# A change to a kernel

A Trainium2 kernel in raw Bass. Each change is traced through the code before it is run; then its result is given, and at the end why.

## The inputs

The reference program's inputs, by name, type and shape:

~~~text
x: float32 [4, 2048, 512]
ctx_1024: float32 [4, 77, 512]
g_xattn: float32 [1]
g_ffn: float32 [1]
L0_ffn_W: float32 [512, 512]
L0_ffn_b: float32 [512]
L0_ffn_lora_down: float32 [4, 100]
L0_ffn_lora_up: float32 [50, 4]
L0_ffn_down_aux: float32 [100, 512]
L0_ffn_up_aux: float32 [512, 50]
~~~

## The kernel

This version passes the check below.

~~~python
from contextlib import ExitStack
import concourse.bass as bass
from concourse import mybir
F32 = mybir.dt.float32
F32R = mybir.dt.float32r
ALU = mybir.AluOpType
ACT = mybir.ActivationFunctionType
AX = mybir.AxisListType
P = 128
EPS = 1e-5
XRING = 8
UNIT = 2
ORING = 4
def build_kernel(nc, x, ctx_in, W, b_gates, low_in, low_out, out):
    B, S, D = x.shape
    V = ctx_in.shape[1]
    RANK = low_in.shape[1] - D
    U = low_out.shape[0]
    KC = D // P
    TB = S // P
    T = B * TB
    HB = XRING
    STATS, ROWS, CENTRE, TURN, PRODUCT, TAKE, SWITCH = HB, HB + 1, HB + 2, HB + 3, HB + 4, HB + 5, 2 * HB - 1
    H = D // 2
    VP = V + 1
    CUT = V - 32
    K2 = V + CUT
    assert TB == 2 * HB and 2 * K2 >= 3 * V and K2 <= P and D == 512
    x_units = x.rearrange("b (u p n) d -> (b u) p n d", p=P, n=UNIT)
    out_units = out.rearrange("b (u p n) d -> (b u) p n d", p=P, n=UNIT)
    with ExitStack() as stack:
        def sb(name, shape, dt=F32):
            return stack.enter_context(nc.sbuf_tensor(name, shape, dt))
        def ps(name, shape, dt=F32):
            return stack.enter_context(nc.psum_tensor(name, shape, dt))
        def sem(name):
            return stack.enter_context(nc.semaphore(name))
        ident = sb("ident", [P, P])
        b_row = sb("b_row", [P, D + 2])
        tg = sb("tg", [P, 2])
        half_neg = sb("half_neg", [P, 1])
        eps = sb("eps", [P, 1])
        bias_g = sb("bias_g", [P, D])
        low_in_sb = sb("low_in_sb", [low_in.shape[0], RANK + D])
        low_out_sb = sb("low_out_sb", [U, RANK + D])
        up_t_sb = sb("up_t_sb", [RANK, D])
        dn_sb = sb("dn_sb", [RANK, D])
        dn_bn = sb("dn_bn", [RANK, 6])
        dn_mv = sb("dn_mv", [RANK, 2])
        w_rows = sb("w_rows", [P, KC, D])
        w_cent = sb("w_cent", [P, KC, D])
        w_bn = sb("w_bn", [P, KC, 6])
        w_mv = sb("w_mv", [P, KC, 2])
        wc = sb("wc", [P, KC, 2, D + VP], F32R)
        c_rows = sb("c_rows", [V, D])
        c_bn = sb("c_bn", [V, 6])
        c_mv = sb("c_mv", [V, 2])
        c_cent = sb("c_cent", [V, D])
        ct = sb("ct", [P, 2, KC, V], F32R)
        v_hi = sb("v_hi", [V, 2 * D], F32R)
        v_lo = sb("v_lo", [V, 2 * D], F32R)
        stacks = sb("stacks", [K2, 2, 2, 2 * D], F32R)
        x_sb = sb("x_sb", [P, XRING, D])
        xT = sb("xT", [P, 2, 2, KC, P], F32R)
        bn = sb("bn", [P, 2, 6])
        mv = sb("mv", [P, 4, 2])
        var_eps = sb("var_eps", [P, 4])
        rstd = sb("rstd", [P, 4])
        s_max = sb("s_max", [P, 2])
        neg_max = sb("neg_max", [P, 2])
        expd = sb("expd", [P, 2, V])
        e_sum = sb("e_sum", [P, 2])
        e_inv = sb("e_inv", [P, 2])
        p_ext = sb("p_ext", [P, 4 * V])
        pT = sb("pT", [K2, 2, P], F32R)
        x1 = sb("x1", [P, 2, D])
        x1_sum = sb("x1_sum", [P, 2])
        x1_nmean = sb("x1_nmean", [P, 2])
        squares = sb("squares", [P, D])
        x1_var = sb("x1_var", [P, 4])
        var1_eps = sb("var1_eps", [P, 4])
        rstd1 = sb("rstd1", [P, 4])
        y_sb = sb("y_sb", [P, 4, D])
        x1_bias = sb("x1_bias", [P, 4, D])
        o_sb = sb("o_sb", [P, ORING, D])
        y_ps = ps("y_ps", [P, 2, 2, D])
        a_ps = ps("a_ps", [P, D])
        xt_ps = ps("xt_ps", [P, 2, KC, P])
        c_ps = ps("c_ps", [P, D])
        ct_ps = c_ps[:, 0:KC * V].rearrange("p (c v) -> p c v", c=KC)
        def scores(j):
            return y_ps[:, j, 1, H:H + V]
        def p_transposed(j):
            return y_ps[0:K2, j, 0, H:D].rearrange("p (s r) -> p s r", s=2)
        def w_bank(c):
            return y_ps[:, c // 2, c % 2, :]
        ld_x = [sem(f"ld_x{i}") for i in range(XRING // UNIT)]
        st_o = [sem(f"st_o{i}") for i in range(ORING // UNIT)]
        ld_w = [sem(f"ld_w{i}") for i in range(2)]
        ld_b, ld_low, ld_ctx = (sem(n) for n in ("ld_b", "ld_low", "ld_ctx"))
        zeroed, ident_ok, tg_ok, biasg_ok = (sem(n) for n in ("zeroed", "ident_ok", "tg_ok", "biasg_ok"))
        low_mm, dn_own, dn_ok, up_ok = (sem(n) for n in ("low_mm", "dn_own", "dn_ok", "up_ok"))
        w_own, w_centred, w_tr, w_hi_ok, w_lo_ok = (sem(n) for n in ("w_own", "w_centred", "w_tr", "w_hi_ok", "w_lo_ok"))
        c_own, c_centred, c_tr, ct_hi_ok, ct_lo_ok = (sem(n) for n in ("c_own", "c_centred", "c_tr", "ct_hi_ok", "ct_lo_ok"))
        c_cols, cw_mm, v_hi_ok, v_lo_ok = (sem(n) for n in ("c_cols", "cw_mm", "v_hi_ok", "v_lo_ok"))
        stacked = [sem(f"stacked{i}") for i in range(2)]
        xt_ready, xh_ready, xl_ready, x_done = (sem(n) for n in ("xt_ready", "xh_ready", "xl_ready", "x_done"))
        bn_ok, mv_ready, rs_own, rstd_ready = (sem(n) for n in ("bn_ok", "mv_ready", "rs_own", "rstd_ready"))
        max_own, nmax_ready, exp_done, inv_own, hi_own, p_ready = (
            sem(n) for n in ("max_own", "nmax_ready", "exp_done", "inv_own", "hi_own", "p_ready"))
        s_ready, pt_ready, pT_ready, a_ready, y_ready, y_right_ok, y_left_ok = (
            sem(n) for n in ("s_ready", "pt_ready", "pT_ready", "a_ready", "y_ready", "y_right_ok", "y_left_ok"))
        x1_ready, nmean_ready, var1_ready, x1b_ready, rs1_own, rstd1_ready, out_ready = (
            sem(n) for n in ("x1_ready", "nmean_ready", "var1_ready", "x1b_ready", "rs1_own", "rstd1_ready", "out_ready"))
        def all_tiles(eng, step, prep):
            for k in range(-2, HB):
                step(k, k)
            with eng.Fori(0, B - 1) as n:
                for k in range(HB, 2 * HB):
                    step(n * TB + k, k)
                    prep(n + 1, k)
                for k in range(2 * HB, 3 * HB):
                    step(n * TB + k, k)
            for k in range(HB, 2 * HB + 1):
                step((B - 1) * TB + k, k)
        def real(t):
            return not isinstance(t, int) or 0 <= t < T
        def first(t, n):
            return isinstance(t, int) and t < n
        def x_landed(eng, t, k):
            eng.wait_ge(ld_x[k % XRING // UNIT], 16 * (unit_turn(t, k, XRING) + 1))
        def unit_turn(t, k, ring):
            return t // ring if isinstance(t, int) else (t - k % ring) // ring
        block = stack.enter_context(nc.Block())
        @block.sync
        def _(sp):
            def ready(v):
                return v if isinstance(v, int) else sp.snap(v)
            def load_x(u, slot):
                sp.dma_start(x_sb[:, UNIT * slot:UNIT * slot + UNIT, :],
                             x_units[bass.ds(u, 1)].rearrange("o p n d -> p (o n) d")).then_inc(ld_x[slot], 16)
            def load_ctx(n):
                sp.dma_start(c_rows[:, :], ctx_in[bass.ds(n, 1)].rearrange("o v d -> (o v) d")).then_inc(ld_ctx, 16)
            def stack_rows(n, part):
                if isinstance(n, int):
                    sp.wait_ge(zeroed, 1)
                else:
                    sp.wait_ge(y_ready, TB * n - (HB if part == 0 else 0))
                sp.wait_ge(v_hi_ok, 2 * n + 2)
                sp.wait_ge(v_lo_ok, 2 * n + 2)
                hi, lo, to = v_hi[:, :].bitcast(F32), v_lo[:, :].bitcast(F32), stacks[:, part, :, :].bitcast(F32)
                for rows, source in ((to[0:V, 0, :], lo), (to[V:K2, 0, :], hi[0:CUT, :]),
                                     (to[0:V - CUT, 1, :], hi[CUT:V, :]), (to[V - CUT:2 * V - CUT, 1, :], hi)):
                    sp.dma_start(rows, source).then_inc(stacked[part], 16)
            def unit(u, k, load):
                o, i = k % (ORING // UNIT), k % (XRING // UNIT)
                u = ready(u)
                u_load = ready(u + XRING // UNIT) if load else None
                sp.wait_ge(out_ready, UNIT * u + UNIT)
                sp.dma_start(out_units[bass.ds(u, 1)].rearrange("o p n d -> p (o n) d"),
                             o_sb[:, UNIT * o:UNIT * o + UNIT, :]).then_inc(st_o[o], 16)
                if load:
                    load_x(u_load, i)
            sp.dma_start(low_in_sb[:, :], low_in).then_inc(ld_low, 16)
            sp.dma_start(low_out_sb[:, :], low_out).then_inc(ld_low, 16)
            load_x(0, 0)
            for u in range(1, XRING // UNIT):
                load_x(u, u)
            for part in range(2):
                stack_rows(0, part)
            NU = TB // UNIT
            with sp.Fori(0, B - 1) as n:
                for k in range(NU):
                    if k == 1:
                        n_load = ready(n + 1)
                        sp.wait_ge(v_lo_ok, 2 * n + 2)
                        load_ctx(n_load)
                    if k >= NU - 2:
                        stack_rows(n + 1, k - (NU - 2))
                    unit(n * NU + k, k, True)
            for k in range(NU):
                unit((B - 1) * NU + k, k, k < NU - XRING // UNIT)
            for s in st_o:
                sp.wait_ge(s, 16 * (T // ORING))
        @block.gpsimd
        def _(pool):
            pool.memset(ident[:, :], 0.0).then_inc(ident_ok, 1)
            pool.memset(half_neg[:, :], -0.5).then_inc(ident_ok, 1)
            pool.memset(eps[:, :], EPS).then_inc(ident_ok, 1)
            pool.wait_ge(ident_ok, 3)
            pool.affine_select(out=ident[:, :], in_=ident[:, :], compare_op=ALU.not_equal, fill=1.0,
                               base=0, pattern=[[-1, P]], channel_multiplier=1).then_inc(ident_ok, 1)
            pool.memset(stacks[:, :, 1, :].bitcast(F32), 0.0).then_inc(zeroed, 1)
            pool.memset(wc[:, :, :, D + V:D + VP].bitcast(F32), 0.0).then_inc(zeroed, 1)
            def step(t, k):
                if real(t - 1):
                    j, q = (k - 1) % 2, (k - 1) % 4
                    if first(t - 1, 1):
                        pool.wait_ge(biasg_ok, 1)
                    pool.wait_ge(x1_ready, t)
                    if not first(t, 5):
                        pool.wait_ge(out_ready, t - 4)
                    pool.tensor_tensor(x1_bias[:, q, :], x1[:, j, :], bias_g[:, :], ALU.add).then_inc(x1b_ready, 1)
                    pool.wait_ge(var1_ready, t)
                    pool.tensor_tensor(var1_eps[:, q:q + 1], x1_var[:, q:q + 1], eps[:, :], ALU.add)\
                        .then_inc(rs1_own, 1)
                    pool.wait_ge(rs1_own, t)
                    pool.tensor_tensor(rstd1[:, q:q + 1], var1_eps[:, q:q + 1], half_neg[:, :], ALU.pow)\
                        .then_inc(rstd1_ready, 1)
                if real(t + 2):
                    q = (k + 2) % 4
                    pool.wait_ge(mv_ready, t + 3)
                    pool.tensor_tensor(var_eps[:, q:q + 1], mv[:, q, 1:2], eps[:, :], ALU.add).then_inc(rs_own, 1)
                    pool.wait_ge(rs_own, t + 3)
                    pool.tensor_tensor(rstd[:, q:q + 1], var_eps[:, q:q + 1], half_neg[:, :], ALU.pow)\
                        .then_inc(rstd_ready, 1)
            def prep(n, k):
                pass
            all_tiles(pool, step, prep)
        @block.scalar
        def _(act):
            for i in range(2):
                act.dma_start(w_rows[:, 2 * i:2 * i + 2, :],
                              W.rearrange("(c p) d -> p c d", p=P)[:, 2 * i:2 * i + 2, :]).then_inc(ld_w[i], 16)
            act.dma_start(b_row[:, :], b_gates.partition_broadcast(P)).then_inc(ld_b, 16)
            act.dma_start(c_rows[:, :], ctx_in[0]).then_inc(ld_ctx, 16)
            def prep(n, k):
                if k == STATS:
                    act.wait_ge(ld_ctx, 16 * n + 16)
                    if not isinstance(n, int):
                        for s in stacked:
                            act.wait_ge(s, 64 * n)
                    act.activation(v_hi[:, 0:D], c_rows[:, :], ACT.Copy, scale=tg[0:V, 0:1]).then_inc(v_hi_ok, 1)
                if k == TURN:
                    act.wait_ge(c_tr, n + 1)
                    act.activation(ct[:, 0, :, :], ct_ps, ACT.Copy).then_inc(ct_hi_ok, 1)
                if k == TAKE:
                    act.wait_ge(cw_mm, n + 1)
                    act.activation(v_hi[:, D:2 * D], c_ps[0:V, :], ACT.Copy, scale=tg[0:V, 0:1]).then_inc(v_hi_ok, 1)
            def ctx_columns(n):
                if isinstance(n, int):
                    act.wait_ge(zeroed, 2)
                else:
                    act.wait_ge(s_ready, TB * n)
                act.wait_ge(ct_lo_ok, n + 1)
                for part in range(2):
                    act.activation(wc[:, :, part, D:D + V], ct[:, part, :, :].bitcast(F32), ACT.Copy).then_inc(c_cols, 1)
            act.wait_ge(ld_b, 16)
            act.activation(tg[:, :], b_row[:, D:D + 2], ACT.Tanh).then_inc(tg_ok, 1)
            act.wait_ge(low_mm, 2)
            act.activation(up_t_sb[:, :], c_ps[0:RANK, :], ACT.Copy).then_inc(up_ok, 1)
            act.wait_ge(tg_ok, 1)
            prep(0, STATS)
            prep(0, TURN)
            ctx_columns(0)
            act.activation(bias_g[:, :], b_row[:, 0:D], ACT.Copy, scale=tg[:, 1:2]).then_inc(biasg_ok, 1)
            for c in range(KC):
                act.wait_ge(w_tr, c + 1)
                act.activation(wc[:, c, 0, 0:D], w_bank(c), ACT.Copy, scale=tg[:, 1:2]).then_inc(w_hi_ok, 1)
            def step(t, k):
                if real(t - 1):
                    act.wait_ge(pt_ready, t)
                    if not first(t, 2):
                        act.wait_ge(y_ready, t - 1)
                    act.activation(pT[:, :, :], p_transposed((k - 1) % 2), ACT.Copy).then_inc(pT_ready, 1)
                if real(t + 1):
                    j = (k + 1) % 2
                    act.wait_ge(xt_ready, t + 2)
                    if not first(t, 1):
                        act.wait_ge(x_done, t)
                    act.activation(xT[:, j, 0, :, :], xt_ps[:, j, :, :], ACT.Copy).then_inc(xh_ready, 1)
                if real(t):
                    j = k % 2
                    act.wait_ge(nmax_ready, t + 1)
                    act.activation(expd[:, j, :], scores(j), ACT.Exp, bias=neg_max[:, j:j + 1],
                                   scale=rstd[:, k % 4:k % 4 + 1], accum_out=e_sum[:, j:j + 1]).then_inc(exp_done, 1)
                if real(t - 1):
                    j, q = (k - 1) % 2, (k - 1) % 4
                    act.wait_ge(y_ready, t)
                    if not first(t, 5):
                        act.wait_ge(out_ready, t - 4)
                    act.activation(y_sb[:, q, H:D], y_ps[:, j, 1, 0:H], ACT.Copy).then_inc(y_right_ok, 1)
                    act.activation(y_sb[:, q, 0:H], y_ps[:, j, 0, 0:H], ACT.Copy).then_inc(y_left_ok, 1)
                if k == SWITCH and not isinstance(t, int):
                    ctx_columns((t - k) // TB + 1)
                if real(t - 1):
                    j, q = (k - 1) % 2, (k - 1) % 4
                    act.wait_ge(nmean_ready, t)
                    if not first(t, 2):
                        act.wait_ge(var1_ready, t - 1)
                    act.activation(squares[:, :], x1[:, j, :], ACT.Square, bias=x1_nmean[:, j:j + 1], scale=D ** -0.5,
                                   accum_out=x1_var[:, q:q + 1]).then_inc(var1_ready, 1)
                if k == 0 and isinstance(t, int):
                    prep(0, TAKE)
            all_tiles(act, step, prep)
        @block.tensor
        def _(pe):
            pe.wait_ge(ld_low, 32)
            pe.matmul(a_ps[0:RANK, :], low_in_sb[:, 0:RANK], low_in_sb[:, RANK:RANK + D], start=True, stop=True)\
                .then_inc(low_mm, 1)
            pe.matmul(c_ps[0:RANK, :], low_out_sb[:, 0:RANK], low_out_sb[:, RANK:RANK + D], start=True, stop=True)\
                .then_inc(low_mm, 1)
            def prep(n, k):
                if k == TURN:
                    pe.wait_ge(c_centred, n + 1)
                    if isinstance(n, int):
                        pe.wait_ge(up_ok, 1)
                        pe.wait_ge(ident_ok, 4)
                    else:
                        pe.wait_ge(v_lo_ok, 2 * n)
                    for c in range(KC):
                        mm = pe.transpose(ct_ps[:, c, :], c_cent[:, c * P:(c + 1) * P], ident[0:V, 0:V])
                    mm.then_inc(c_tr, 1)
                if k == PRODUCT:
                    pe.wait_ge(ct_hi_ok, n + 1)
                    pe.wait_ge(ct_lo_ok, n + 1)
                    if isinstance(n, int):
                        pe.wait_ge(w_lo_ok, KC)
                    m = 0
                    for c in range(KC):
                        for lhs, rhs in ((0, 0), (0, 1), (1, 0)):
                            mm = pe.matmul(c_ps[0:V, :], ct[:, lhs, c, :], wc[:, c, rhs, 0:D],
                                           start=(m == 0), stop=(m == 3 * KC - 1))
                            m += 1
                    mm.then_inc(cw_mm, 1)
            def x_transposes(t, k):
                x_landed(pe, t, k)
                if not first(t, 2):
                    pe.wait_ge(xl_ready, t - 1)
                for c in range(KC):
                    mm = pe.transpose(xt_ps[:, k % 2, c, :], x_sb[:, k % XRING, c * P:(c + 1) * P], ident[:, :])
                mm.then_inc(xt_ready, 1)
            def x_product(t, k, h, chunks):
                n = H if h == 0 else H + VP
                for c in chunks:
                    for part, w in ((0, 0), (0, 1), (1, 0)):
                        mm = pe.matmul(y_ps[:, k % 2, h, 0:n], xT[:, k % 2, part, c, :], wc[:, c, w, h * H:h * H + n],
                                       start=(c == 0 and part == 0 and w == 0),
                                       stop=(c == KC - 1 and part == 1), skip_group_check=True)
                if c == KC - 1:
                    mm.then_inc(s_ready if h == 1 else x_done, 1)
            def p_transposes(t, k):
                pe.wait_ge(p_ready, t + 1)
                for s in range(2):
                    mm = pe.matmul(p_transposed(k % 2)[:, s, :], p_ext[:, s * K2:(s + 1) * K2], ident[:, :],
                                   is_transpose=True, start=False, stop=True, skip_group_check=True)
                mm.then_inc(pt_ready, 1)
            def p_product(t, k):
                pe.wait_ge(pT_ready, t + 1)
                pair = k % TB // HB
                if k % HB == 0:
                    pe.wait_ge(stacked[pair], 64 * (t // TB + 1) if isinstance(t, int) else 4 * (t - k % TB + TB))
                if not first(t, 1):
                    pe.wait_ge(x1_ready, t)
                for s in range(2):
                    mm = pe.matmul(a_ps[:, :], pT[:, s, :], stacks[:, pair, s, 0:D], start=(s == 0), stop=(s == 1))
                mm.then_inc(a_ready, 1)
                for h in (1, 0):
                    for s in range(2):
                        mm = pe.matmul(y_ps[:, k % 2, h, 0:H], pT[:, s, :], stacks[:, pair, s, D + h * H:D + (h + 1) * H],
                                       start=False, stop=(s == 1), skip_group_check=True)
                mm.then_inc(y_ready, 1)
            def step(t, k):
                if first(t, 1) and real(t):
                    prep(0, PRODUCT)
                if real(t):
                    pe.wait_ge(xl_ready, t + 1)
                    if not first(t, 2):
                        pe.wait_ge(y_right_ok, t - 1)
                    if k % TB == 0:
                        pe.wait_ge(c_cols, 2 * (t // TB) + 2 if isinstance(t, int) else (t + TB) // (TB // 2))
                    x_product(t, k, 1, range(KC - 1))
                if real(t - 1):
                    p_transposes(t - 1, k - 1)
                if real(t + 1):
                    x_transposes(t + 1, k + 1)
                if real(t):
                    x_product(t, k, 1, range(KC - 1, KC))
                if real(t - 1):
                    p_product(t - 1, k - 1)
                if real(t):
                    if not first(t, 2):
                        pe.wait_ge(y_left_ok, t - 1)
                    x_product(t, k, 0, range(KC))
            pe.wait_ge(dn_ok, 1)
            pe.wait_ge(up_ok, 1)
            for c in range(KC):
                pe.matmul(w_bank(c), dn_sb[:, c * P:(c + 1) * P], up_t_sb[:, :], start=True, stop=False,
                          skip_group_check=True)
            prep(0, TURN)
            pe.wait_ge(w_centred, KC)
            for c in range(KC):
                for o in range(KC):
                    mm = pe.matmul(w_bank(c)[:, o * P:(o + 1) * P], w_cent[:, o, c * P:(c + 1) * P], ident[:, :],
                                   is_transpose=True, start=False, stop=True, skip_group_check=True)
                mm.then_inc(w_tr, 1)
            all_tiles(pe, step, prep)
        @block.vector
        def _(dve):
            dve.memset(p_ext[:, :], 0.0).then_inc(hi_own, 1)
            def prep(n, k):
                if k == STATS:
                    dve.wait_ge(ld_ctx, 16 * n + 16)
                    dve.bn_stats(c_bn[:, :], c_rows[:, :]).then_inc(c_own, 1)
                if k == ROWS:
                    dve.wait_ge(c_own, 2 * n + 1)
                    dve.wait_ge(v_hi_ok, 2 * n + 1)
                    dve.scalar_tensor_tensor(out=v_lo[:, 0:D], in0=c_rows[:, :], scalar=tg[0:V, 0:1],
                                             in1=v_hi[:, 0:D].bitcast(F32), op0=ALU.mult, op1=ALU.subtract)\
                        .then_inc(v_lo_ok, 1)
                    dve.bn_aggr(c_mv[:, :], c_bn[:, :]).then_inc(c_own, 1)
                if k == CENTRE:
                    dve.wait_ge(c_own, 2 * n + 2)
                    dve.tensor_scalar(c_cent[:, :], c_rows[:, :], c_mv[:, 0:1], None, ALU.subtract)\
                        .then_inc(c_centred, 1)
                if k == TURN:
                    dve.wait_ge(ct_hi_ok, n + 1)
                    dve.tensor_tensor(ct[:, 1, :, :], ct_ps, ct[:, 0, :, :].bitcast(F32), ALU.subtract)\
                        .then_inc(ct_lo_ok, 1)
                if k == TAKE:
                    dve.wait_ge(v_hi_ok, 2 * n + 2)
                    dve.scalar_tensor_tensor(out=v_lo[:, D:2 * D], in0=c_ps[0:V, :], scalar=tg[0:V, 0:1],
                                             in1=v_hi[:, D:2 * D].bitcast(F32), op0=ALU.mult, op1=ALU.subtract)\
                        .then_inc(v_lo_ok, 1)
            def centre_w(half):
                dve.wait_ge(ld_w[half], 16)
                mine = range(2 * half, 2 * half + 2)
                for c in mine:
                    dve.bn_stats(w_bn[:, c, :], w_rows[:, c, :]).then_inc(w_own, 1)
                for c in mine:
                    dve.wait_ge(w_own, 2 * half + c + 1)
                    dve.bn_aggr(w_mv[:, c, :], w_bn[:, c, :]).then_inc(w_own, 1)
                for c in mine:
                    dve.wait_ge(w_own, 2 * half + 2 + c + 1)
                    dve.tensor_scalar(w_cent[:, c, :], w_rows[:, c, :], w_mv[:, c, 0:1], None, ALU.subtract)\
                        .then_inc(w_centred, 1)
            centre_w(0)
            dve.wait_ge(low_mm, 1)
            dve.bn_stats(dn_bn[:, :], a_ps[0:RANK, :]).then_inc(dn_own, 1)
            dve.wait_ge(dn_own, 1)
            dve.bn_aggr(dn_mv[:, :], dn_bn[:, :]).then_inc(dn_own, 1)
            dve.wait_ge(dn_own, 2)
            dve.tensor_scalar(dn_sb[:, :], a_ps[0:RANK, :], dn_mv[:, 0:1], None, ALU.subtract).then_inc(dn_ok, 1)
            centre_w(1)
            dve.wait_ge(tg_ok, 1)
            for k in (STATS, ROWS, CENTRE, TURN):
                prep(0, k)
            for c in range(KC):
                dve.wait_ge(w_hi_ok, c + 1)
                dve.scalar_tensor_tensor(out=wc[:, c, 1, 0:D], in0=w_bank(c), scalar=tg[:, 1:2],
                                         in1=wc[:, c, 0, 0:D].bitcast(F32), op0=ALU.mult, op1=ALU.subtract)\
                    .then_inc(w_lo_ok, 1)
            p_pair = p_ext[:, :].rearrange("p (a v) -> p a v", a=2)[:, :, 0:V].bitcast(F32R)
            def output(t, k):
                q = k % 4
                dve.wait_ge(y_left_ok, t + 1)
                dve.wait_ge(rstd1_ready, t + 1)
                dve.wait_ge(x1b_ready, t + 1)
                if not first(t, ORING):
                    dve.wait_ge(st_o[q // UNIT], 16 * unit_turn(t, k, ORING))
                dve.scalar_tensor_tensor(out=o_sb[:, q, :], in0=y_sb[:, q, :], scalar=rstd1[:, q:q + 1],
                                         in1=x1_bias[:, q, :], op0=ALU.mult, op1=ALU.add).then_inc(out_ready, 1)
            def step(t, k):
                j, i = k % 2, (k - 1) % 2
                if real(t):
                    dve.wait_ge(s_ready, t + 1)
                    dve.reduce_max(s_max[:, j:j + 1], scores(j), AX.X).then_inc(max_own, 1)
                    dve.wait_ge(max_own, t + 1)
                    dve.wait_ge(rstd_ready, t + 1)
                    dve.tensor_scalar(neg_max[:, j:j + 1], s_max[:, j:j + 1], rstd[:, k % 4:k % 4 + 1], -1.0,
                                      ALU.mult, ALU.mult).then_inc(nmax_ready, 1)
                if real(t + 1):
                    dve.wait_ge(xh_ready, t + 2)
                    dve.tensor_tensor(xT[:, i, 1, :, :], xt_ps[:, i, :, :], xT[:, i, 0, :, :].bitcast(F32),
                                      ALU.subtract).then_inc(xl_ready, 1)
                if real(t):
                    dve.wait_ge(exp_done, t + 1)
                    dve.reciprocal(e_inv[:, j:j + 1], e_sum[:, j:j + 1]).then_inc(inv_own, 1)
                    dve.wait_ge(inv_own, t + 1)
                    if first(t, 1):
                        dve.wait_ge(hi_own, 1)
                    else:
                        dve.wait_ge(pt_ready, t)
                    dve.tensor_scalar(p_pair, expd[:, j:j + 1, :].to_broadcast([P, 2, V]), e_inv[:, j:j + 1], None,
                                      ALU.mult).then_inc(hi_own, 1)
                    dve.wait_ge(hi_own, t + 2)
                    dve.scalar_tensor_tensor(out=p_ext[:, V:2 * V].bitcast(F32R), in0=expd[:, j, :],
                                             scalar=e_inv[:, j:j + 1], in1=p_ext[:, 0:V],
                                             op0=ALU.mult, op1=ALU.subtract).then_inc(p_ready, 1)
                if real(t - 1):
                    dve.wait_ge(a_ready, t)
                    if not first(t, 3):
                        dve.wait_ge(var1_ready, t - 2)
                        dve.wait_ge(x1b_ready, t - 2)
                    dve.scalar_tensor_tensor(out=x1[:, i, :], in0=a_ps[:, :], scalar=1.0,
                                             in1=x_sb[:, (k - 1) % XRING, :], op0=ALU.mult, op1=ALU.add,
                                             accum_out=x1_sum[:, i:i + 1]).then_inc(x1_ready, 1)
                    dve.wait_ge(x1_ready, t)
                    dve.tensor_scalar(x1_nmean[:, i:i + 1], x1_sum[:, i:i + 1], -D ** -1.5, None, ALU.mult)\
                        .then_inc(nmean_ready, 1)
                if real(t + 2):
                    x_landed(dve, t + 2, k + 2)
                    dve.bn_stats(bn[:, j, :], x_sb[:, (k + 2) % XRING, :]).then_inc(bn_ok, 1)
                if real(t + 2):
                    dve.wait_ge(bn_ok, t + 3)
                if real(t - 2):
                    output(t - 2, k - 2)
                if real(t + 2):
                    dve.bn_aggr(mv[:, (k + 2) % 4, :], bn[:, j, :]).then_inc(mv_ready, 1)
                if first(t, 1) and real(t):
                    prep(0, TAKE)
            all_tiles(dve, step, prep)
            output(T - 1, TB - 1)
def kernel(x, ctx_1024, g_xattn, g_ffn, L0_ffn_W, L0_ffn_b, L0_ffn_lora_down, L0_ffn_lora_up,
           L0_ffn_down_aux, L0_ffn_up_aux):
    import numpy as np
    import concourse.bacc as bacc
    from concourse.bass_utils import run_bass_kernel_spmd
    nc = bacc.Bacc("TRN2", target_bir_lowering=False, num_devices=1)
    ins = {
        "x": x, "ctx": ctx_1024, "w": L0_ffn_W,
        "b_gates": np.concatenate([L0_ffn_b, g_xattn, g_ffn]),
        "low_in": np.concatenate([np.transpose(L0_ffn_lora_down), L0_ffn_down_aux], axis=1),
        "low_out": np.concatenate([L0_ffn_lora_up, np.transpose(L0_ffn_up_aux)], axis=1),
    }
    arrays, args = {}, []
    for name, a in ins.items():
        arrays[f"in_{name}"] = np.ascontiguousarray(a)
        args.append(nc.dram_tensor(f"in_{name}", arrays[f"in_{name}"].shape, mybir.dt.from_np(arrays[f"in_{name}"].dtype),
                                   kind="ExternalInput").ap())
    out = nc.dram_tensor("out", x.shape, F32, kind="ExternalOutput").ap()
    build_kernel(nc, *args, out)
    r = run_bass_kernel_spmd(nc, [arrays], core_ids=[0])
    return r.results[0]["out"]
~~~

## The check

Each version is built for the chip and then run in the instruction-level simulator with its race detector on. The run must end, and the outputs must be finite and agree with the reference within bounds. A version can fail by a data race, a semaphore race, a deadlock, NaN or inf, wrong values, a read of memory that it has not written, or a refusal by the build. The simulator fills memory that was never written with NaN and refuses most reads of bytes that still belong to an earlier tile. The race detector takes semaphore waits and drains, with what follows from them, as order. Queue order serves between TensorE's matmuls and transposes, except in the row-tile case below; on another engine it does not order a compute instruction's write after an earlier compute instruction's read, whatever the distance. It also counts as data races, when nothing orders them, two engines on one PSUM bank and 32-partition quadrant, reads included; two matmuls from different row tiles of one tiling mode into one bank and quadrant; and two Pool instructions in which different Q7 cores both read or both write the same 16 partitions, the cores being counted from each operand's start partition. A wait on an engine's compute instruction covers its earlier compute instructions. Most reads of SBUF or PSUM bytes last written under another tensor's name are refused, padding included.

## Change 1, to the kernel above

~~~diff
--- before.py
+++ after.py
@@ -14,8 +14,9 @@
 def build_kernel(nc, x, ctx_in, W, b_gates, low_in, low_out, out):
     B, S, D = x.shape
     V = ctx_in.shape[1]
-    RANK = low_in.shape[1] - D
+    LR = low_in.shape[1] - D
     U = low_out.shape[0]
+    LQ = 32
     KC = D // P
     TB = S // P
     T = B * TB
@@ -41,16 +42,17 @@
         half_neg = sb("half_neg", [P, 1])
         eps = sb("eps", [P, 1])
         bias_g = sb("bias_g", [P, D])
-        low_in_sb = sb("low_in_sb", [low_in.shape[0], RANK + D])
-        low_out_sb = sb("low_out_sb", [U, RANK + D])
-        up_t_sb = sb("up_t_sb", [RANK, D])
-        dn_sb = sb("dn_sb", [RANK, D])
-        dn_bn = sb("dn_bn", [RANK, 6])
-        dn_mv = sb("dn_mv", [RANK, 2])
+        low_in_sb = sb("low_in_sb", [low_in.shape[0], LR + D])
+        low_out_sb = sb("low_out_sb", [U, LR + D])
+        up_st = sb("up_st", [LR, D], F32R)
+        dn_st = sb("dn_st", [LR, D], F32R)
+        dn_bn = sb("dn_bn", [LR, 6])
+        dn_mv = sb("dn_mv", [LR, 2])
         w_rows = sb("w_rows", [P, KC, D])
         w_cent = sb("w_cent", [P, KC, D])
-        w_bn = sb("w_bn", [P, KC, 6])
-        w_mv = sb("w_mv", [P, KC, 2])
+        w_bn = sb("w_bn", [P, 2, 6])
+        w_mv = sb("w_mv", [P, 2, 2])
+        w_nmean = sb("w_nmean", [P, 2])
         wc = sb("wc", [P, KC, 2, D + VP], F32R)
         c_rows = sb("c_rows", [V, D])
         c_bn = sb("c_bn", [V, 6])
@@ -97,10 +99,11 @@
         ld_x = [sem(f"ld_x{i}") for i in range(XRING // UNIT)]
         st_o = [sem(f"st_o{i}") for i in range(ORING // UNIT)]
         ld_w = [sem(f"ld_w{i}") for i in range(2)]
-        ld_b, ld_low, ld_ctx = (sem(n) for n in ("ld_b", "ld_low", "ld_ctx"))
+        ld_b, ld_gates, ld_in, ld_out, ld_ctx = (sem(n) for n in ("ld_b", "ld_gates", "ld_in", "ld_out", "ld_ctx"))
         zeroed, ident_ok, tg_ok, biasg_ok = (sem(n) for n in ("zeroed", "ident_ok", "tg_ok", "biasg_ok"))
-        low_mm, dn_own, dn_ok, up_ok = (sem(n) for n in ("low_mm", "dn_own", "dn_ok", "up_ok"))
-        w_own, w_centred, w_tr, w_hi_ok, w_lo_ok = (sem(n) for n in ("w_own", "w_centred", "w_tr", "w_hi_ok", "w_lo_ok"))
+        low_mm, dn_own, dn_ok, up_hi_ok, up_ok = (sem(n) for n in ("low_mm", "dn_own", "dn_ok", "up_hi_ok", "up_ok"))
+        w_centred = [sem(f"w_centred{i}") for i in range(2)]
+        w_own, w_nmean_ok, w_tr, w_hi_ok, w_lo_ok = (sem(n) for n in ("w_own", "w_nmean_ok", "w_tr", "w_hi_ok", "w_lo_ok"))
         c_own, c_centred, c_tr, ct_hi_ok, ct_lo_ok = (sem(n) for n in ("c_own", "c_centred", "c_tr", "ct_hi_ok", "ct_lo_ok"))
         c_cols, cw_mm, v_hi_ok, v_lo_ok = (sem(n) for n in ("c_cols", "cw_mm", "v_hi_ok", "v_lo_ok"))
         stacked = [sem(f"stacked{i}") for i in range(2)]
@@ -113,7 +116,7 @@
         x1_ready, nmean_ready, var1_ready, x1b_ready, rs1_own, rstd1_ready, out_ready = (
             sem(n) for n in ("x1_ready", "nmean_ready", "var1_ready", "x1b_ready", "rs1_own", "rstd1_ready", "out_ready"))
         def all_tiles(eng, step, prep):
-            for k in range(-2, HB):
+            for k in range(0, HB):
                 step(k, k)
             with eng.Fori(0, B - 1) as n:
                 for k in range(HB, 2 * HB):
@@ -132,6 +135,9 @@
         def unit_turn(t, k, ring):
             return t // ring if isinstance(t, int) else (t - k % ring) // ring
         block = stack.enter_context(nc.Block())
+        def load_w(eng, half):
+            eng.dma_start(w_rows[:, 2 * half:2 * half + 2, :],
+                          W.rearrange("(c p) d -> p c d", p=P)[:, 2 * half:2 * half + 2, :]).then_inc(ld_w[half], 16)
         @block.sync
         def _(sp):
             def ready(v):
@@ -161,8 +167,9 @@
                              o_sb[:, UNIT * o:UNIT * o + UNIT, :]).then_inc(st_o[o], 16)
                 if load:
                     load_x(u_load, i)
-            sp.dma_start(low_in_sb[:, :], low_in).then_inc(ld_low, 16)
-            sp.dma_start(low_out_sb[:, :], low_out).then_inc(ld_low, 16)
+            sp.dma_start(low_in_sb[:, :], low_in).then_inc(ld_in, 16)
+            sp.dma_start(low_out_sb[:, :], low_out).then_inc(ld_out, 16)
+            load_w(sp, 1)
             load_x(0, 0)
             for u in range(1, XRING // UNIT):
                 load_x(u, u)
@@ -219,11 +226,10 @@
             all_tiles(pool, step, prep)
         @block.scalar
         def _(act):
-            for i in range(2):
-                act.dma_start(w_rows[:, 2 * i:2 * i + 2, :],
-                              W.rearrange("(c p) d -> p c d", p=P)[:, 2 * i:2 * i + 2, :]).then_inc(ld_w[i], 16)
-            act.dma_start(b_row[:, :], b_gates.partition_broadcast(P)).then_inc(ld_b, 16)
+            load_w(act, 0)
             act.dma_start(c_rows[:, :], ctx_in[0]).then_inc(ld_ctx, 16)
+            act.dma_start(b_row[:, D:D + 2], b_gates[D:D + 2].partition_broadcast(P)).then_inc(ld_gates, 16)
+            act.dma_start(b_row[:, 0:D], b_gates[0:D].partition_broadcast(P)).then_inc(ld_b, 16)
             def prep(n, k):
                 if k == STATS:
                     act.wait_ge(ld_ctx, 16 * n + 16)
@@ -245,18 +251,6 @@
                 act.wait_ge(ct_lo_ok, n + 1)
                 for part in range(2):
                     act.activation(wc[:, :, part, D:D + V], ct[:, part, :, :].bitcast(F32), ACT.Copy).then_inc(c_cols, 1)
-            act.wait_ge(ld_b, 16)
-            act.activation(tg[:, :], b_row[:, D:D + 2], ACT.Tanh).then_inc(tg_ok, 1)
-            act.wait_ge(low_mm, 2)
-            act.activation(up_t_sb[:, :], c_ps[0:RANK, :], ACT.Copy).then_inc(up_ok, 1)
-            act.wait_ge(tg_ok, 1)
-            prep(0, STATS)
-            prep(0, TURN)
-            ctx_columns(0)
-            act.activation(bias_g[:, :], b_row[:, 0:D], ACT.Copy, scale=tg[:, 1:2]).then_inc(biasg_ok, 1)
-            for c in range(KC):
-                act.wait_ge(w_tr, c + 1)
-                act.activation(wc[:, c, 0, 0:D], w_bank(c), ACT.Copy, scale=tg[:, 1:2]).then_inc(w_hi_ok, 1)
             def step(t, k):
                 if real(t - 1):
                     act.wait_ge(pt_ready, t)
@@ -290,22 +284,43 @@
                         act.wait_ge(var1_ready, t - 1)
                     act.activation(squares[:, :], x1[:, j, :], ACT.Square, bias=x1_nmean[:, j:j + 1], scale=D ** -0.5,
                                    accum_out=x1_var[:, q:q + 1]).then_inc(var1_ready, 1)
-                if k == 0 and isinstance(t, int):
-                    prep(0, TAKE)
+            act.wait_ge(ld_gates, 16)
+            act.activation(tg[:, :], b_row[:, D:D + 2], ACT.Tanh).then_inc(tg_ok, 1)
+            act.wait_ge(ld_w[1], 16)
+            for i in range(2):
+                act.activation(w_cent[:, 2 + i, :], w_rows[:, 2 + i, :], ACT.Copy, scale=-1.0 / D,
+                               accum_out=w_nmean[:, i:i + 1]).then_inc(w_nmean_ok, 1)
+            for i in range(2):
+                act.wait_ge(w_nmean_ok, i + 1)
+                act.activation(w_cent[:, 2 + i, :], w_rows[:, 2 + i, :], ACT.Identity, bias=w_nmean[:, i:i + 1])\
+                    .then_inc(w_centred[1], 1)
+            act.wait_ge(low_mm, 2)
+            act.activation(up_st[:, :], c_ps[0:LR, :], ACT.Copy).then_inc(up_hi_ok, 1)
+            step(-1, -1)
+            act.wait_ge(tg_ok, 1)
+            prep(0, STATS)
+            prep(0, TURN)
+            for c in range(KC):
+                act.wait_ge(w_tr, c + 1)
+                act.activation(wc[:, c, 0, 0:D], w_bank(c), ACT.Copy, scale=tg[:, 1:2]).then_inc(w_hi_ok, 1)
+            ctx_columns(0)
+            prep(0, TAKE)
+            act.wait_ge(ld_b, 16)
+            act.activation(bias_g[:, :], b_row[:, 0:D], ACT.Copy, scale=tg[:, 1:2]).then_inc(biasg_ok, 1)
             all_tiles(act, step, prep)
         @block.tensor
         def _(pe):
-            pe.wait_ge(ld_low, 32)
-            pe.matmul(a_ps[0:RANK, :], low_in_sb[:, 0:RANK], low_in_sb[:, RANK:RANK + D], start=True, stop=True)\
+            pe.wait_ge(ld_in, 16)
+            pe.matmul(a_ps[0:LR, :], low_in_sb[:, 0:LR], low_in_sb[:, LR:LR + D], start=True, stop=True)\
                 .then_inc(low_mm, 1)
-            pe.matmul(c_ps[0:RANK, :], low_out_sb[:, 0:RANK], low_out_sb[:, RANK:RANK + D], start=True, stop=True)\
+            pe.wait_ge(ld_out, 16)
+            pe.matmul(c_ps[0:LR, :], low_out_sb[:, 0:LR], low_out_sb[:, LR:LR + D], start=True, stop=True)\
                 .then_inc(low_mm, 1)
             def prep(n, k):
                 if k == TURN:
                     pe.wait_ge(c_centred, n + 1)
                     if isinstance(n, int):
                         pe.wait_ge(up_ok, 1)
-                        pe.wait_ge(ident_ok, 4)
                     else:
                         pe.wait_ge(v_lo_ok, 2 * n)
                     for c in range(KC):
@@ -314,11 +329,11 @@
                 if k == PRODUCT:
                     pe.wait_ge(ct_hi_ok, n + 1)
                     pe.wait_ge(ct_lo_ok, n + 1)
-                    if isinstance(n, int):
-                        pe.wait_ge(w_lo_ok, KC)
                     m = 0
                     for c in range(KC):
-                        for lhs, rhs in ((0, 0), (0, 1), (1, 0)):
+                        for lhs, rhs in ((0, 0), (1, 0), (0, 1)):
+                            if isinstance(n, int) and lhs == 0:
+                                pe.wait_ge(w_lo_ok if rhs else w_hi_ok, c + 1)
                             mm = pe.matmul(c_ps[0:V, :], ct[:, lhs, c, :], wc[:, c, rhs, 0:D],
                                            start=(m == 0), stop=(m == 3 * KC - 1))
                             m += 1
@@ -361,8 +376,6 @@
                                        start=False, stop=(s == 1), skip_group_check=True)
                 mm.then_inc(y_ready, 1)
             def step(t, k):
-                if first(t, 1) and real(t):
-                    prep(0, PRODUCT)
                 if real(t):
                     pe.wait_ge(xl_ready, t + 1)
                     if not first(t, 2):
@@ -382,33 +395,42 @@
                     if not first(t, 2):
                         pe.wait_ge(y_left_ok, t - 1)
                     x_product(t, k, 0, range(KC))
+            def w_transposes(half):
+                for i in range(2):
+                    pe.wait_ge(w_centred[half], i + 1)
+                    o = 2 * half + i
+                    for c in range(KC):
+                        pe.transpose(w_bank(c)[:, o * P:(o + 1) * P], w_cent[:, o, c * P:(c + 1) * P], ident[:, :])
+            pe.wait_ge(ident_ok, 4)
+            w_transposes(0)
+            step(-1, -1)
+            w_transposes(1)
             pe.wait_ge(dn_ok, 1)
             pe.wait_ge(up_ok, 1)
             for c in range(KC):
-                pe.matmul(w_bank(c), dn_sb[:, c * P:(c + 1) * P], up_t_sb[:, :], start=True, stop=False,
-                          skip_group_check=True)
+                pe.matmul(w_bank(c), dn_st[:, c * P:(c + 1) * P], up_st[:, :], start=False, stop=True,
+                          skip_group_check=True).then_inc(w_tr, 1)
             prep(0, TURN)
-            pe.wait_ge(w_centred, KC)
-            for c in range(KC):
-                for o in range(KC):
-                    mm = pe.matmul(w_bank(c)[:, o * P:(o + 1) * P], w_cent[:, o, c * P:(c + 1) * P], ident[:, :],
-                                   is_transpose=True, start=False, stop=True, skip_group_check=True)
-                mm.then_inc(w_tr, 1)
+            prep(0, PRODUCT)
             all_tiles(pe, step, prep)
         @block.vector
         def _(dve):
             dve.memset(p_ext[:, :], 0.0).then_inc(hi_own, 1)
+            def ctx_rows_lo(n):
+                dve.wait_ge(c_own, 2 * n + 1)
+                dve.wait_ge(v_hi_ok, 2 * n + 1)
+                dve.scalar_tensor_tensor(out=v_lo[:, 0:D], in0=c_rows[:, :], scalar=tg[0:V, 0:1],
+                                         in1=v_hi[:, 0:D].bitcast(F32), op0=ALU.mult, op1=ALU.subtract)\
+                    .then_inc(v_lo_ok, 1)
+            def ctx_mean(n):
+                dve.bn_aggr(c_mv[:, :], c_bn[:, :]).then_inc(c_own, 1)
             def prep(n, k):
                 if k == STATS:
                     dve.wait_ge(ld_ctx, 16 * n + 16)
                     dve.bn_stats(c_bn[:, :], c_rows[:, :]).then_inc(c_own, 1)
                 if k == ROWS:
-                    dve.wait_ge(c_own, 2 * n + 1)
-                    dve.wait_ge(v_hi_ok, 2 * n + 1)
-                    dve.scalar_tensor_tensor(out=v_lo[:, 0:D], in0=c_rows[:, :], scalar=tg[0:V, 0:1],
-                                             in1=v_hi[:, 0:D].bitcast(F32), op0=ALU.mult, op1=ALU.subtract)\
-                        .then_inc(v_lo_ok, 1)
-                    dve.bn_aggr(c_mv[:, :], c_bn[:, :]).then_inc(c_own, 1)
+                    ctx_rows_lo(n)
+                    ctx_mean(n)
                 if k == CENTRE:
                     dve.wait_ge(c_own, 2 * n + 2)
                     dve.tensor_scalar(c_cent[:, :], c_rows[:, :], c_mv[:, 0:1], None, ALU.subtract)\
@@ -422,34 +444,6 @@
                     dve.scalar_tensor_tensor(out=v_lo[:, D:2 * D], in0=c_ps[0:V, :], scalar=tg[0:V, 0:1],
                                              in1=v_hi[:, D:2 * D].bitcast(F32), op0=ALU.mult, op1=ALU.subtract)\
                         .then_inc(v_lo_ok, 1)
-            def centre_w(half):
-                dve.wait_ge(ld_w[half], 16)
-                mine = range(2 * half, 2 * half + 2)
-                for c in mine:
-                    dve.bn_stats(w_bn[:, c, :], w_rows[:, c, :]).then_inc(w_own, 1)
-                for c in mine:
-                    dve.wait_ge(w_own, 2 * half + c + 1)
-                    dve.bn_aggr(w_mv[:, c, :], w_bn[:, c, :]).then_inc(w_own, 1)
-                for c in mine:
-                    dve.wait_ge(w_own, 2 * half + 2 + c + 1)
-                    dve.tensor_scalar(w_cent[:, c, :], w_rows[:, c, :], w_mv[:, c, 0:1], None, ALU.subtract)\
-                        .then_inc(w_centred, 1)
-            centre_w(0)
-            dve.wait_ge(low_mm, 1)
-            dve.bn_stats(dn_bn[:, :], a_ps[0:RANK, :]).then_inc(dn_own, 1)
-            dve.wait_ge(dn_own, 1)
-            dve.bn_aggr(dn_mv[:, :], dn_bn[:, :]).then_inc(dn_own, 1)
-            dve.wait_ge(dn_own, 2)
-            dve.tensor_scalar(dn_sb[:, :], a_ps[0:RANK, :], dn_mv[:, 0:1], None, ALU.subtract).then_inc(dn_ok, 1)
-            centre_w(1)
-            dve.wait_ge(tg_ok, 1)
-            for k in (STATS, ROWS, CENTRE, TURN):
-                prep(0, k)
-            for c in range(KC):
-                dve.wait_ge(w_hi_ok, c + 1)
-                dve.scalar_tensor_tensor(out=wc[:, c, 1, 0:D], in0=w_bank(c), scalar=tg[:, 1:2],
-                                         in1=wc[:, c, 0, 0:D].bitcast(F32), op0=ALU.mult, op1=ALU.subtract)\
-                    .then_inc(w_lo_ok, 1)
             p_pair = p_ext[:, :].rearrange("p (a v) -> p a v", a=2)[:, :, 0:V].bitcast(F32R)
             def output(t, k):
                 q = k % 4
@@ -507,8 +501,44 @@
                     output(t - 2, k - 2)
                 if real(t + 2):
                     dve.bn_aggr(mv[:, (k + 2) % 4, :], bn[:, j, :]).then_inc(mv_ready, 1)
-                if first(t, 1) and real(t):
-                    prep(0, TAKE)
+            dve.wait_ge(ld_w[0], 16)
+            for c in range(2):
+                dve.bn_stats(w_bn[:, c, :], w_rows[:, c, :]).then_inc(w_own, 1)
+            for c in range(2):
+                dve.wait_ge(w_own, c + 1)
+                dve.bn_aggr(w_mv[:, c, :], w_bn[:, c, :]).then_inc(w_own, 1)
+            for c in range(2):
+                dve.wait_ge(w_own, 2 + c + 1)
+                dve.tensor_scalar(w_cent[:, c, :], w_rows[:, c, :], w_mv[:, c, 0:1], None, ALU.subtract)\
+                    .then_inc(w_centred[0], 1)
+            dve.wait_ge(low_mm, 1)
+            dve.bn_stats(dn_bn[:, :], a_ps[0:LR, :]).then_inc(dn_own, 1)
+            dve.wait_ge(dn_own, 1)
+            dve.bn_aggr(dn_mv[:, :], dn_bn[:, :]).then_inc(dn_own, 1)
+            dve.wait_ge(dn_own, 2)
+            dve.tensor_scalar(dn_st[:, :], a_ps[0:LR, :], dn_mv[:, 0:1], None, ALU.subtract).then_inc(dn_own, 1)
+            dve.wait_ge(dn_own, 3)
+            dve.scalar_tensor_tensor(out=dn_st[2 * LQ:LR, :], in0=a_ps[2 * LQ:LR, :], scalar=dn_mv[2 * LQ:LR, 0:1],
+                                     in1=dn_st[2 * LQ:LR, :].bitcast(F32), op0=ALU.subtract, op1=ALU.subtract)\
+                .then_inc(dn_ok, 1)
+            dve.wait_ge(up_hi_ok, 1)
+            dve.tensor_tensor(up_st[LQ:2 * LQ, :], c_ps[LQ:2 * LQ, :], up_st[LQ:2 * LQ, :].bitcast(F32),
+                              ALU.subtract).then_inc(up_ok, 1)
+            prep(0, STATS)
+            dve.wait_ge(c_own, 1)
+            ctx_mean(0)
+            prep(0, CENTRE)
+            step(-2, -2)
+            step(-1, -1)
+            prep(0, TURN)
+            dve.wait_ge(tg_ok, 1)
+            for c in range(KC):
+                dve.wait_ge(w_hi_ok, c + 1)
+                dve.scalar_tensor_tensor(out=wc[:, c, 1, 0:D], in0=w_bank(c), scalar=tg[:, 1:2],
+                                         in1=wc[:, c, 0, 0:D].bitcast(F32), op0=ALU.mult, op1=ALU.subtract)\
+                    .then_inc(w_lo_ok, 1)
+            ctx_rows_lo(0)
+            prep(0, TAKE)
             all_tiles(dve, step, prep)
             output(T - 1, TB - 1)
 def kernel(x, ctx_1024, g_xattn, g_ffn, L0_ffn_W, L0_ffn_b, L0_ffn_lora_down, L0_ffn_lora_up,
@@ -517,11 +547,16 @@
     import concourse.bacc as bacc
     from concourse.bass_utils import run_bass_kernel_spmd
     nc = bacc.Bacc("TRN2", target_bir_lowering=False, num_devices=1)
+    def thrice(a):
+        wide = np.zeros((a.shape[0], 64 + a.shape[1]), a.dtype)
+        for q in range(3):
+            wide[:, 32 * q:32 * q + a.shape[1]] = a
+        return wide
     ins = {
         "x": x, "ctx": ctx_1024, "w": L0_ffn_W,
         "b_gates": np.concatenate([L0_ffn_b, g_xattn, g_ffn]),
-        "low_in": np.concatenate([np.transpose(L0_ffn_lora_down), L0_ffn_down_aux], axis=1),
-        "low_out": np.concatenate([L0_ffn_lora_up, np.transpose(L0_ffn_up_aux)], axis=1),
+        "low_in": np.concatenate([thrice(np.transpose(L0_ffn_lora_down)), L0_ffn_down_aux], axis=1),
+        "low_out": np.concatenate([thrice(L0_ffn_lora_up), np.transpose(L0_ffn_up_aux)], axis=1),
     }
     arrays, args = {}, []
     for name, a in ins.items():
~~~

### Trace

1. Hunks in order.
- RANK becomes LR; LQ = 32 is added.
- `up_st` and `dn_st` (F32R, LR rows) replace `up_t_sb` and `dn_sb`; `w_bn` and `w_mv` shrink to two chunks; `w_nmean` is new.
- Semaphores: `ld_low` splits into `ld_in` and `ld_out`; `ld_gates`, `up_hi_ok` and `w_nmean_ok` are new; `w_centred` becomes a pair.
- `all_tiles` starts at k = 0 instead of -2, for every caller.
- `load_w` is shared; SP loads half 1, ACT half 0.
- The Pool hunk carries only `all_tiles(pool, step, prep)` as context.
- ACT: new prologue with half 1 centring, `step(-1, -1)`, `prep(0, TAKE)`.
- PE: `w_transposes` by `pe.transpose` first, low-rank matmuls afterwards with `start=False`; PRODUCT leaves step and has finer waits.
- DVE: prologue reordered, with `step(-2, -2)` and `step(-1, -1)`.
- Host: `thrice` lays the low-rank factors out three times.

2. Low-rank operands. With rank r, LR = 64 + r, and `thrice` puts copies at columns 0, 32 and 64 with zeros between. `dn_st` is first the rounded centred value on all rows; then `dn_st[2 * LQ:LR, :]` becomes the remainder. `up_st` is rounded everywhere, and rows 32 to 63 become the remainder. The contraction is hi·hi + hi·lo + lo·hi, as intended. Each DVE instruction has one PSUM input, and its operands start together at partition 64 or 32. `dve.wait_ge(dn_own, 3)` orders the second write after the first; `up_hi_ok` orders DVE after ACT on `c_ps` and `up_st`. PE waits `dn_ok` and `up_ok`. Closed.

3. ACT centring. Pass one writes `w_cent[:, 2 + i, :]` as a by-product and accumulates -mean in `w_nmean`. Pass two overwrites it after `act.wait_ge(w_nmean_ok, i + 1)`, which covers both the accumulator read and the double write. `w_rows` half 1 is guarded by `ld_w[1]`. PE reads after `w_centred[1]`. Closed.

4. DVE centring of half 0. `w_own` runs 1, 2 from bn_stats and 3, 4 from bn_aggr. The waits are c + 1 = 1, 2 and then 3, 4. They agree.

5. Do the prologues block each other? PE runs the two low-rank matmuls, then `ident_ok` 4, then `w_transposes(0)` on DVE's `w_centred[0]`, which needs only `ld_w[0]`. PE `step(-1, -1)` transposes x tile 0 and makes `xt_ready` 1. ACT's `step(-1, -1)` comes after its `w_centred[1]` increments and `up_hi_ok`, and waits for that. DVE passes `low_mm` 1 and `up_hi_ok` 1, then STATS, mean and CENTRE, giving `c_centred` 1. Its `step(-2, -2)` makes `mv_ready` 1; its `step(-1, -1)` waits `xh_ready` 1 and makes `xl_ready` 1 and `mv_ready` 2. PE then issues the low-rank matmuls (`w_tr` 1 to 4), TURN, ACT `ct_hi_ok`, DVE `ct_lo_ok`, then `w_hi_ok`, `w_lo_ok`, PRODUCT and both TAKEs. ACT and DVE do not need PRODUCT before supplying `w_hi_ok` and `w_lo_ok`. The prologues of these three engines finish.

6. PSUM sharing in the prologue. ACT reads `w_bank(c)` after `w_tr` c + 1, DVE after `w_hi_ok` c + 1. PE's next writes to those banks are the x products, after PRODUCT has waited for all four `w_lo_ok`. `c_ps` passes PE, ACT, DVE, PE by `low_mm`, `up_hi_ok`, `up_ok`, then `c_tr`, `ct_hi_ok`, `ct_lo_ok`, `cw_mm`, `v_hi_ok`. Ordered.

7. Do the `w_bank` sums hold? Four transposes fill 128-column slices of one bank, then a matmul with `start=False` must add over all 512 columns. The Trainium skill's PSUM page says a first_mm write clears the written-bits of the whole 2 KiB bank in its quadrants. If `pe.transpose` starts a group each time, only columns 384 to 511 keep their bits, and W in columns 0 to 383 is overwritten by the low-rank term. The removed code and `p_transposes` spell out `start=False`, which suggests that the short form starts a group. Its default is not printed, so this stands as a likely wrong value, not a certain one.

8. Who runs steps -2 and -1 now that `all_tiles` begins with `for k in range(0, HB)`? DVE calls both by hand. For PE and ACT, step(-2, -2) was empty, because t + 1 = -1 is not real; both call `step(-1, -1)`. Pool is the fourth caller. Pool's step has `if real(t + 2):`, so t = -2 served tile 0 and t = -1 served tile 1. The hunk headers leave the Pool section unshifted: after the SP hunk the offset is +7, and `-219 +226` is again +7, so nothing was inserted into Pool before its `all_tiles`. Pool therefore skips tiles 0 and 1.

9. Pool by hand. After the memsets and the select, its first step is t = 0, k = 0. `real(-1)` is false. `real(2)` holds with q = 2: `pool.wait_ge(mv_ready, 3)`. DVE has made 2 in its prologue. The third comes from the bn_aggr near the end of DVE `step(0, 0)`.

DVE `step(0, 0)` meets `s_ready` 1, does reduce_max, then waits `dve.wait_ge(rstd_ready, t + 1)`, that is 1. Only Pool increments `rstd_ready`, at the end of the block it has not entered. So Pool waits for DVE and DVE waits for Pool: a cycle.

10. Would anything else break the cycle? `mv_ready` has only that increment on DVE, and `rstd_ready` only that on Pool. Even if `mv_ready` reached 3, Pool would add 1 to `rs_own` (now 1) and then run `pool.wait_ge(rs_own, t + 3)`, that is 3, with no other incrementer. Both waits are unsatisfiable on every schedule.

11. Remaining places. `load_ctx` waits `v_lo_ok` 2, after the last DVE reader of `c_rows`. `bias_g` is read behind `biasg_ok`, and ACT reads `b_row` behind `ld_gates` and `ld_b` separately. `ctx_columns(0)` waits `zeroed` 2 and `ct_lo_ok` 1. No race is seen before the stop.

12. Weighing. The stop at tile 0 is certain and comes before any output is stored, so the suspected loss of W in step 7 would not be compared. Forecast: Pool stands at `mv_ready` 3, DVE at `rstd_ready` 1, and the run deadlocks.

Verdict before the run: it deadlocks (chance of passing: 2 in 100).

### Result

The version deadlocked.

~~~text
DeadlockException: Deadlock detected!
simulate(): machine quiescent with 35 timeline(s) still parked — deadlock:
  core 0 I-1362: parked on SemWait { wait: SyncWait { sync_type: semaphore, id: 142, ant_name: Some("xl_ready"), wait_mode: sem_ge_imm, wait_value: Some(2), wait_reg: None }, receive_overhead_ns: 29 }
  core 0 I-276: parked on SemWait { wait: SyncWait { sync_type: semaphore, id: 145, ant_name: Some("mv_ready"), wait_mode: sem_ge_imm, wait_value: Some(3), wait_reg: None }, receive_overhead_ns: 35 }
  core 0 I-2889: parked on SemWait { wait: SyncWait { sync_type: semaphore, id: 147, ant_name: Some("rstd_ready"), wait_mode: sem_ge_imm, wait_value: Some(1), wait_reg: None }, receive_overhead_ns: 7 }
[cut]
~~~

## Trying a fix

Steps 8 to 10 found it: I-276 at `mv_ready` 3 is Pool, I-2889 at `rstd_ready` 1 is DVE; `xl_ready` 2 follows, and the rest is cut. Pool needs steps -2 and -1. Step 7's likely loss of W is mended too, by explicit start flags.

~~~diff
--- before.py
+++ after.py
@@ -224,4 +224,6 @@
             def prep(n, k):
                 pass
+            step(-2, -2)
+            step(-1, -1)
             all_tiles(pool, step, prep)
         @block.scalar
@@ -401,5 +403,6 @@
                     o = 2 * half + i
                     for c in range(KC):
-                        pe.transpose(w_bank(c)[:, o * P:(o + 1) * P], w_cent[:, o, c * P:(c + 1) * P], ident[:, :])
+                        pe.matmul(w_bank(c)[:, o * P:(o + 1) * P], w_cent[:, o, c * P:(c + 1) * P], ident[:, :],
+                                  is_transpose=True, start=(o == 0), stop=True, skip_group_check=True)
             pe.wait_ge(ident_ok, 4)
             w_transposes(0)
~~~

Pool now takes `mv_ready` 1 and 2 from the DVE prologue and supplies `rstd_ready` 1 and 2, so `rs_own` meets its wait of 3 at tile 2. Only the first transpose into each `w_bank` clears its bits; the later ones set theirs, and the low-rank matmul adds over all 512 columns. The risk left is a race or numeric slip in the reordered prologue that the deadlock hid; none was found, so passing is likely. Chance of passing: 85 in 100.

The patched version passed the check.

The run confirms that the two added Pool calls cure the deadlock and that the outputs agree with the reference; the patched version was not run on a chip. The patch gives up no part of the change: Pool has back the steps that it ran before. The explicit start flags were a guess at an unprinted default and were not tested alone, so a fault in the short form is not proven.

## Why change 1 failed

The deciding rule is the code's: a wait never ends when the increment that it lacks can come only after that wait, here by way of another engine's wait. In the first passing kernel `range(-2, HB)` gave every caller of `all_tiles` the two early steps, so Pool's `rstd` for tiles 0 and 1 waited only for `mv_ready` 1 and 2, which DVE makes before it waits for `rstd_ready` 1. A chip would hang too: the hang-debugging page of the Trainium skill lists unsatisfiable semaphore waits as a cause of hangs. No chip run of the failing version is shown.

The trace in hindsight. The forecast was right, by the true cause. The deciding steps 8, 9 and 10 hold: Pool alone lost its two early steps, the cycle closes between Pool and DVE, and at t = 0 `rs_own` would stand at 1 against a wait for 3.

Step 7 rested on an unprinted default of `pe.transpose`, and the deadlock left that doubt open, since no output was compared. The patched version does not have the suspected fault: it writes `start=(o == 0)`, so each bank's bits are cleared once, by its first slice, and all four slices keep theirs until the low-rank matmul adds. What step 2 says of each DVE instruction is true only of the two that write remainders; those over all rows start at partition 0, and the verdict does not turn on it.

To carry over. When a shared loop driver drops its warm-up trips and callers must run them by hand, list every engine that calls it. For each, compare its first wait values with the increments made by then, and check that no missing increment depends, directly or through other engines, on something that this engine does after the wait.
